# Final pass over node groups: the second layer norm's apply step moved from the vector engine to the scalar engine, with a longer software pipeline

A Trainium2 kernel in raw Bass, reviewed for correctness before it was run.

## The reference

~~~python
import numpy as np
import jax
import jax.numpy as jnp
def _softmax(x, axis=-1):
    return jax.nn.softmax(x, axis=axis)
def _gelu(x):
    return jax.nn.gelu(x, approximate=True)
def _silu(x):
    return jax.nn.silu(x)
def _sigmoid(x):
    return jax.nn.sigmoid(x)
def _layernorm(x, axis=-1, eps=1e-05):
    m = jnp.mean(x, axis=axis, keepdims=True)
    v = jnp.var(x, axis=axis, keepdims=True)
    return (x - m) / jnp.sqrt(v + eps)
def _scatter_add(tgt, idx, src, axis=0):
    return tgt.at[idx].add(src)
def _segment_sum(src, seg, n):
    return jax.ops.segment_sum(src, seg, n)
kernel_name = 'mk_gnn_resnorm_d2_gnn_r64_5e4c06'
def setup_inputs(seed: int=0):
    np.random.seed(seed)
    _w = jnp.asarray
    def _rec_inputs():
        import jax
        import jax.numpy as jnp
        _gk = jax.random.key(seed)
        x = -0.0002117 + 1 * jax.random.normal(jax.random.fold_in(_gk, 1), (50000, 128), jnp.float32)
        src = jax.random.randint(jax.random.fold_in(_gk, 2), (12500,), 0, 50000, jnp.int32)
        dst = jnp.minimum((50000 * jax.random.uniform(jax.random.fold_in(_gk, 3), (12500,)) ** 2.0).astype(jnp.int32), 49999)
        _o = jnp.argsort(dst, stable=True)
        src = src[_o]
        dst = dst[_o]
        edge_attr_128 = 5.93493e-05 + 1.00006 * jax.random.normal(jax.random.fold_in(_gk, 11), (12500, 128), jnp.float32)
        return (x, src, dst, edge_attr_128)
    x, src, dst, edge_attr_128 = _rec_inputs()
    def _L0_gnn_setup():
        import jax, jax.numpy as jnp
        import numpy as np
        N_NODES = 3125
        N_EDGES = 9375
        D = 128
        L = 3
        BN_EPS = 1e-05
        key = jax.random.key(seed)
        ks = jax.random.split(key, 8)
        x = jax.random.normal(ks[0], (N_NODES, D), dtype=jnp.float32)
        edge_index = jax.random.randint(ks[1], (2, N_EDGES), 0, N_NODES)
        edge_attr = jax.random.normal(ks[2], (N_EDGES, D), dtype=jnp.float32)
        W1 = jax.random.normal(ks[3], (L, D, 2 * D), dtype=jnp.float32) * (1.0 / np.sqrt(D))
        b1 = jnp.zeros((L, 2 * D), dtype=jnp.float32)
        gamma = jnp.ones((L, 2 * D), dtype=jnp.float32)
        beta = jnp.zeros((L, 2 * D), dtype=jnp.float32)
        W2 = jax.random.normal(ks[4], (L, 2 * D, D), dtype=jnp.float32) * (1.0 / np.sqrt(2 * D))
        b2 = jnp.zeros((L, D), dtype=jnp.float32)
        eps = jnp.zeros((L,), dtype=jnp.float32)
        lin_w = jax.random.normal(ks[5], ((L + 1) * D, D), dtype=jnp.float32) * (1.0 / np.sqrt((L + 1) * D))
        lin_b = jnp.zeros((D,), dtype=jnp.float32)
        return {'x': x, 'edge_index': edge_index, 'edge_attr': edge_attr, 'eps': eps, 'W1': W1, 'b1': b1, 'gamma': gamma, 'beta': beta, 'W2': W2, 'b2': b2, 'lin_w': lin_w, 'lin_b': lin_b}
    _L0_gnn_all = _L0_gnn_setup()
    _L0_gnn_in = {k: v for k, v in _L0_gnn_all.items() if k in ('eps', 'W1', 'b1', 'gamma', 'beta', 'W2', 'b2', 'lin_w', 'lin_b')}
    del _L0_gnn_all
    def _L1_gnn_setup():
        import jax, jax.numpy as jnp
        import numpy as np
        key = jax.random.key(seed)
        k1, k2, k3 = jax.random.split(key, 3)
        N, E, D_IN, D_OUT = (50000, 12500, 128, 128)
        x = jax.random.normal(k1, (N, D_IN), dtype=jnp.float32)
        edge_index = jax.random.randint(k2, (2, E), 0, N, dtype=jnp.int64)
        W = jax.random.normal(k3, (D_OUT, D_IN), dtype=jnp.float32) * (1.0 / np.sqrt(D_IN))
        return {'x': x, 'edge_index': edge_index, 'W': W}
    _L1_gnn_all = _L1_gnn_setup()
    _L1_gnn_in = {k: v for k, v in _L1_gnn_all.items() if k in ('W',)}
    del _L1_gnn_all
    return {'x': x, 'src': src, 'dst': dst, 'edge_attr_128': edge_attr_128, 'L0_gnn_eps': _L0_gnn_in['eps'], 'L0_gnn_W1': _L0_gnn_in['W1'], 'L0_gnn_b1': _L0_gnn_in['b1'], 'L0_gnn_gamma': _L0_gnn_in['gamma'], 'L0_gnn_beta': _L0_gnn_in['beta'], 'L0_gnn_W2': _L0_gnn_in['W2'], 'L0_gnn_b2': _L0_gnn_in['b2'], 'L0_gnn_lin_w': _L0_gnn_in['lin_w'], 'L0_gnn_lin_b': _L0_gnn_in['lin_b'], 'L1_gnn_W': _L1_gnn_in['W']}
def reference(x, src, dst, edge_attr_128, L0_gnn_eps, L0_gnn_W1, L0_gnn_b1, L0_gnn_gamma, L0_gnn_beta, L0_gnn_W2, L0_gnn_b2, L0_gnn_lin_w, L0_gnn_lin_b, L1_gnn_W):
    import jax
    import jax.numpy as jnp
    def _L0_gnn_ref(x, edge_index, edge_attr, eps, W1, b1, gamma, beta, W2, b2, lin_w, lin_b):
        import jax, jax.numpy as jnp
        import numpy as np
        N_NODES = 3125
        N_EDGES = 9375
        D = 128
        L = 3
        BN_EPS = 1e-05
        n = x.shape[0]
        src, dst = (edge_index[0], edge_index[1])
        h = x
        h_list = [x]
        for l in range(W1.shape[0]):
            msg = jax.nn.relu(h[src] + edge_attr)
            agg = jax.ops.segment_sum(msg, dst, num_segments=n)
            z = (1.0 + eps[l]) * h + agg
            u = z @ W1[l] + b1[l]
            mu = u.mean(axis=0)
            var = u.var(axis=0)
            u = gamma[l] * (u - mu) * jax.lax.rsqrt(var + BN_EPS) + beta[l]
            u = jax.nn.relu(u)
            h = jax.nn.relu(u @ W2[l] + b2[l])
            h_list.append(h)
        rep = jnp.concatenate(h_list, axis=1)
        return rep @ lin_w + lin_b
    def _L1_gnn_ref(x, edge_index, W):
        import jax, jax.numpy as jnp
        import numpy as np
        h = x @ W.T
        N = x.shape[0]
        src, dst = (edge_index[0], edge_index[1])
        agg = jax.ops.segment_sum(h[src], dst, num_segments=N)
        return agg + h
    edge_index = jnp.stack([src, dst])
    x = _layernorm(x + _L0_gnn_ref(x, edge_index, edge_attr_128, L0_gnn_eps, L0_gnn_W1, L0_gnn_b1, L0_gnn_gamma, L0_gnn_beta, L0_gnn_W2, L0_gnn_b2, L0_gnn_lin_w, L0_gnn_lin_b), axis=-1)
    x = _layernorm(x + _L1_gnn_ref(x, edge_index, L1_gnn_W), axis=-1)
    return x
_drawn_inputs = setup_inputs
def setup_inputs(seed=0):
    import zlib
    import numpy as np
    out = dict(_drawn_inputs(seed))
    spreads = {'L0_gnn_eps': (0.0, 0.8),
     'L0_gnn_b1': (0.0, 0.8),
     'L0_gnn_gamma': (1.0, 0.2),
     'L0_gnn_beta': (0.0, 0.1),
     'L0_gnn_b2': (0.0, 0.1),
     'L0_gnn_lin_b': (0.0, 0.1)}
    factors = {}
    for name, (base, spread) in spreads.items():
        noise = np.random.default_rng([zlib.crc32(name.encode()), seed]).standard_normal(out[name].shape)
        drawn = base * np.exp(spread * noise) if base else spread * noise
        out[name] = jnp.asarray(drawn.astype(out[name].dtype))
    for name, factor in factors.items():
        out[name] = (out[name] * factor).astype(out[name].dtype)
    return out
~~~

## The kernel before

This version passed the check below.

Parts that the change does not touch are left out, as marked.

~~~python
from contextlib import ExitStack
import concourse.bass as bass
from concourse import mybir
F32 = mybir.dt.float32
I32 = mybir.dt.int32
BF16 = mybir.dt.bfloat16
ALU = mybir.AluOpType
ACT = mybir.ActivationFunctionType
P = 128
D = 128
NODES = 50000
EDGES = 12500
LAYERS = 3
R = 4
GROUP = P * R
GROUPS = -(-NODES // GROUP)
PAIRS = GROUPS // 2
ROWS = GROUPS * GROUP
TAIL_P = (NODES - (GROUPS - 1) * GROUP) // R
TILES = -(-EDGES // P)
TAIL_E = EDGES - (TILES - 1) * P
CT = 7
CPAIRS = TILES // CT // 2
FAR = 1 << 20
INV_N = 1.0 / NODES
EPS = 1e-5
HALVES = ((0, 4), (4, 7))
BATCH_DMAS = 6
XS = GROUPS // (2 * CPAIRS)
X_LAG = 4
BN_STEPS = 14
def steps(eng, end):
    yield 0
    with eng.Fori(1, end) as i:
        yield i
def group_steps(eng, stages):
    def step(i, k):
        for do, lead in stages:
            t = k + lead
            if not isinstance(i, int) or 0 <= 2 * i + t < GROUPS:
                do(i + t // 2, t % 2)
    head, tail = 3, PAIRS - 1
    step(-1, 1)
    for s in range(2 * head):
        step(s // 2, s % 2)
    with eng.Fori(head, tail) as i:
        step(i, 0)
        step(i, 1)
    for s in range(2 * tail, 2 * tail + 6):
        step(s // 2, s % 2)
def gnn_kernel(nc, x, src, dst, edge_attr, eps, W1, b1, gamma, beta, W2, b2, lin_w, lin_b, Wc, out):
    ds = bass.ds
    H = [None] + [nc.dram_tensor(f"h{l}_rows", [GROUPS, P, R * D], F32).ap() for l in range(1, LAYERS + 1)]
    Z = nc.dram_tensor("z_rows", [GROUPS, P, R * D], F32).ap()
    HD = nc.dram_tensor("h_at_dst", [2 * CPAIRS, P, CT * D], F32).ap()
    GR = nc.dram_tensor("g_rows", [GROUPS, P, R * D], F32).ap()
    LAST = nc.dram_tensor("last_rows_dram", [1, TILES, D], F32).ap()
    H_flat = [x] + [h.rearrange("g p (r d) -> (g p r) d", r=R) for h in H[1:]]
    Z_flat = Z.rearrange("g p (r d) -> (g p r) d", r=R)
    GR_flat = GR.rearrange("g p (r d) -> (g p r) d", r=R)
    BODY = (GROUPS - 1) * GROUP
    x_groups = x[0:BODY, :].rearrange("(g p r) d -> g p r d", p=P, r=R)
    x_tail = x[BODY:NODES, :].rearrange("(p r) d -> p r d", r=R)
    out_groups = out[0:BODY, :].rearrange("(g p r) d -> g p (r d)", p=P, r=R)
    out_tail = out[BODY:NODES, :].rearrange("(p r) d -> p (r d)", r=R)
    ea_tiles = edge_attr[0:(TILES - 1) * P, :].rearrange("(t p) d -> p t d", p=P)
    with ExitStack() as ctx:
        def sb(name, shape, dt=F32):
            return ctx.enter_context(nc.sbuf_tensor(name, shape, dt))
        def sem(name):
            return ctx.enter_context(nc.semaphore(name))
        def sems(name, n=2):
            return [sem(f"{name}{k}") for k in range(n)]
        def bufs(name, shape, dt=F32):
            return [sb(f"{name}{k}", shape, dt) for k in range(2)]
        ident = sb("ident", [P, P])
        eq_all = sb("eq_all", [P, TILES * P], BF16)
        sel_all = sb("sel_all", [TILES, TILES * P], BF16)
        later = sb("later", [TILES, TILES], BF16)
        id_rows = sb("id_rows", [TILES, 3, P], I32)
        id_float = sb("id_float", [TILES, 4, P])
        same_next = sb("same_next", [TILES, P])
        dst_c = sb("dst_c", [P, TILES])
        rep_c = sb("rep_c", [P, TILES])
        src_i = sb("src_i", [P, TILES], I32)
        dst_i = sb("dst_i", [P, TILES], I32)
        put_i = sb("put_i", [P, TILES], I32)
        w1 = sb("w1", [P, 2 * D])
        w2 = sb("w2", [P, 2, D])
        lin = sb("lin", [P, LAYERS + 1, D])
        wc_in = sb("wc_in", [P, D])
        wcT = sb("wcT", [P, D])
        b2_bc = sb("b2_bc", [P, 1, D])
        linb_bc = sb("linb_bc", [P, 1, D])
        bn_in = sb("bn_in", [P, 3, 2])
        eps_in = sb("eps_in", [P, LAYERS])
        self_w = sb("self_w", [P, LAYERS])
        pair_end = sb("pair_end", [1, PAIRS], I32)
        pair_end_f = sb("pair_end_f", [1, PAIRS])
        first_dst = sb("first_dst", [1, 2 * CPAIRS])
        put_need_f = sb("put_need_f", [1, 2, PAIRS])
        put_need = sb("put_need", [1, 2, PAIRS], I32)
        reach = sb("reach", [1, 2 * CPAIRS], I32)
        gram = sb("gram", [P, D + 1])
        cross = sb("cross", [P, D + 1])
        zz = sb("zz", [P, D])
        zmean = sb("zmean", [P, 1])
        zw = sb("zw", [P, 2 * D])
        ones = sb("ones", [P, 1])
        eps_c = sb("eps_c", [P, 1])
        bn_mu = sb("bn_mu", [P, 2])
        bn_sq = sb("bn_sq", [P, 2])
        bn_var = sb("bn_var", [P, 2])
        bn_std = sb("bn_std", [P, 2])
        bn_scale = sb("bn_scale", [P, 2])
        bn_bias = sb("bn_bias", [P, 2])
        A = sb("A", [P, TILES, D])
        last_rows = sb("last_rows", [TILES, D])
        got = bufs("got", [P, CT, D])
        ea = bufs("ea", [P, CT, D])
        msg = bufs("msg", [P, CT, D])
        sel = bufs("sel", [P, CT * P])
        tot = bufs("tot", [P, CT, D])
        mix = bufs("mix", [P, CT, D + 2])
        get_ix = bufs("get_ix", [P, CT], I32)
        put_ix = bufs("put_ix", [P, CT], I32)
        estat = bufs("estat", [P, CT, 6])
        emv = bufs("emv", [P, CT, 2])
        estd = bufs("estd", [P, CT])
# ... lines 130 to 140 left out
        fmv = [sb(f"fmv{k}", [P, 2, R, 2]) for k in range(2)]
        fstd = [sb(f"fstd{k}", [P, 2, R]) for k in range(2)]
        fnm = [sb(f"fnm{k}", [P, 2, R]) for k in range(2)]
        fy = hsum
        fx2 = [t[:, 0:R, :] for t in msg]
        fx2T = z
        fg = hp
        fs = [t[:, 0:R * D].rearrange("p (r d) -> p r d", d=D) for t in sel]
        fo = [t[:, 0:R, :] for t in ea]
        psZ = ctx.enter_context(nc.psum_tensor("psZ", [P, 512], F32))
        psU = ctx.enter_context(nc.psum_tensor("psU", [P, 4, 512], F32))
        psH = [ctx.enter_context(nc.psum_tensor(f"psH{k}", [P, 512], F32)) for k in range(2)]
        psG = ctx.enter_context(nc.psum_tensor("psG", [P, 512], F32))
# ... lines 154 to 171 left out
        f_in = sems("f_in"); f_T = sems("f_T"); f_copied = sems("f_copied"); f_lin = sems("f_lin"); f_y = sems("f_y")
        f_stat = sem("f_stat"); f_rec = sem("f_rec"); f_var = sem("f_var"); f_std = sem("f_std"); f_norm = sem("f_norm"); f_norm2 = sem("f_norm2"); f_std2 = sem("f_std2"); f_rec2 = sem("f_rec2"); f_stat2 = sem("f_stat2"); f_var2 = sem("f_var2"); f_x2 = sems("f_x2")
        f_x2T = sems("f_x2T"); f_x2c = sems("f_x2c"); f_w = sems("f_w"); f_g = sems("f_g"); f_s = sems("f_s"); f_o = sems("f_o")
        f_stored = sems("f_stored"); e_out = sem("e_out"); e_stat = sem("e_stat"); e_var = sem("e_var"); e_std = sem("e_std"); e_rec = sem("e_rec"); e_nm = sem("e_nm"); bn_step = sem("bn_step"); out_done = sems("out_done")
        def plain(eng):
            eng.sem_inc(passed, 1)
        block = ctx.enter_context(nc.Block())
        @block.sync
        def _(sp):
# ... lines 181 to 194 left out
            def store_x(c, q):
                sp.wait_ge(x_scaled, c * XS + q + 1)
                sp.dma_start(Z[ds(c * XS + q, 1), :, :].rearrange("o p (r d) -> (o p) r d", r=R), xg[q][:, :, 0:D]).then_inc(z_built[q], 16)
            def pass_x(c, first=False, tail=False):
                for q in range(XS):
                    if q >= X_LAG:
# ... lines 201 to 207 left out
                    plain(sp)
                    if tail and q == XS - 1:
                        sp.dma_start(xg[q][0:TAIL_P, :, 0:D], x_tail).then_inc(x_in[q], 16)
                    else:
                        sp.dma_start(xg[q][:, :, 0:D], x_groups[ds(c * XS + q, 1), :, :, :].rearrange("o p r d -> (o p) r d")).then_inc(x_in[q], 16)
            def load_hd(l, j, k):
# ... lines 214 to 218 left out
            def load_ea(l, j, k, last=False):
# ... lines 220 to 222 left out
                if last:
                    sp.dma_start(ea[k][:, 0:CT - 1, :], ea_tiles[:, c:c + CT - 1, :]).then_inc(ea_in[k], 16)
                    sp.dma_start(ea[k][0:TAIL_E, CT - 1, :], edge_attr[(TILES - 1) * P:EDGES, :]).then_inc(ea_tail_in, 16)
                else:
                    sp.dma_start(ea[k][:, :, :], ea_tiles[:, ds(c, CT), :]).then_inc(ea_in[k], 16)
            def load_last_rows(l):
# ... lines 229 to 232 left out
                sp.dma_start(last_rows[:, :], LAST.rearrange("o t d -> (o t) d")).then_inc(last_in, 16)
            def h_group(y, g, to, done, tail=False):
                if y:
                    sp.dma_start(to, H[y][ds(g, 1), :, :].rearrange("o p (r d) -> (o p) r d", r=R)).then_inc(done, 16)
                elif tail:
                    sp.dma_start(to[0:TAIL_P], x_tail).then_inc(done, 16)
                else:
                    sp.dma_start(to, x_groups[ds(g, 1), :, :, :].rearrange("o p r d -> (o p) r d")).then_inc(done, 16)
            def load_rows(l, n, i):
# ... lines 242 to 262 left out
            for l in range(LAYERS):
# ... lines 264 to 279 left out
                if l == 0:
                    c = 2 * CPAIRS - 1
                    pass_x(c, tail=True)
                    for q in range(XS - X_LAG, XS):
                        store_x(c, q)
# ... lines 285 to 304 left out
            def load_f(i, k, last=False):
                if not isinstance(i, int) or i:
                    for half in range(2):
                        sp.wait_ge(f_T[half], 4 * i + 2 * k - 2)
                for y in range(LAYERS + 1):
                    h_group(y, 2 * i + k, fh[k][y], f_in[k], last and k == 1)
            def store_f(i, k, tail=False):
                sp.wait_ge(f_g[k], i + 1)
                sp.dma_start(GR[ds(2 * i + k, 1), :, :].rearrange("o p (r d) -> (o p) r d", r=R), fg[k][:, :, :]).then_inc(f_stored[k], 16)
                sp.wait_ge(f_s[k], i + 1)
                sp.dma_start(Z[ds(2 * i + k, 1), :, :].rearrange("o p (r d) -> (o p) r d", r=R), fs[k]).then_inc(f_stored[k], 16)
                sp.wait_ge(f_o[k], i + 1)
                if tail:
                    sp.dma_start(out_tail.rearrange("p (r d) -> p r d", r=R), fo[k][0:TAIL_P]).then_inc(f_stored[k], 16)
                else:
                    sp.dma_start(out_groups[ds(2 * i + k, 1), :, :].rearrange("o p (r d) -> (o p) r d", r=R), fo[k]).then_inc(f_stored[k], 16)
            for i in range(3):
                for k in range(2):
# ... lines 323 to 334 left out
            for k in range(2):
                store_f(PAIRS - 1, k, tail=k == 1)
            load_last_rows(LAYERS)
            for k in range(2):
                sp.wait_ge(f_stored[k], 48 * PAIRS)
            for j in steps(sp, CPAIRS):
                for k in range(2):
# ... lines 342 to 345 left out
        def _(pool):
# ... lines 347 to 385 left out
            def gather_src(l, j, k, rows):
                if l < LAYERS:
                    pool.wait_ge(hd_stored[k], 16 * CPAIRS * (l + 1))
                    pool.wait_ge(got_used[k], l * CPAIRS + j)
                else:
                    pool.wait_ge(tile_sum[k], l * CPAIRS + j)
                c = 2 * j + k
                stage(src_i, get_ix[k], c, staged_src, l * 2 * CPAIRS + c + 1)
                gather(rows, got[k], get_ix[k], src_in[k])
            def gather_dst(l, j, k, rows):
                c = 2 * j + k
                if l:
                    need = pool.value_load(reach[0:1, ds(c, 1)], min_val=16, max_val=16 * PAIRS)
                    for kk in range(2):
                        if l < LAYERS:
                            pool.wait_ge(z_stored[kk], need + 16 * PAIRS * (l - 1))
                        else:
                            pool.wait_ge(f_stored[kk], need * 3)
                    pool.wait_ge(got_used[k], l * CPAIRS)
                pool.wait_ge(hd_stored[k], 16 * (l * CPAIRS + j))
# ... lines 406 to 455 left out
            for k in range(2):
                pool.wait_ge(f_stored[k], 48 * PAIRS)
            gather_all_src(LAYERS, GR_flat)
            for j in steps(pool, CPAIRS):
# ... lines 460 to 468 left out
        def _(dve):
# ... lines 470 to 569 left out
                        dve.tensor_scalar(z_new[k][:, :, 0:D], hsum[k][:, :, :], 0.0, self_w[:, l + 1:l + 2], ALU.max, ALU.mult).then_inc(z_new_up[k], 1)
            dve.wait_ge(w_up, 16)
            after(dve.tensor_scalar(self_w[:, :], eps_in[:, :], 1.0, None, ALU.add))
            def mask_sel(c):
                part = sel_all[:, ds(c * 2 * CT * P, 2 * CT * P)].rearrange("j (t e) -> j t e", e=P)
                mask = later[:, ds(c * 2 * CT, 2 * CT)]
                dve.tensor_tensor(part, part, mask.unsqueeze(2).to_broadcast([TILES, 2 * CT, P]), ALU.mult).then_inc(sel_done, 1)
            for c in steps(dve, CPAIRS):
                mask_sel(c)
                scale_x(c)
            for l in range(LAYERS):
                done = [0]
                def step(ins):
                    ins.then_inc(bn_step, 1)
                    done[0] += 1
                    dve.wait_ge(bn_step, l * BN_STEPS + done[0])
                dve.wait_ge(weights_in, 16 * BATCH_DMAS * (l + 1))
                for j in steps(dve, CPAIRS - 1):
                    make_msg(l, j, 0)
                    if l == 0:
                        scale_x(CPAIRS + j)
                    make_msg(l, j, 1)
                make_msg(l, CPAIRS - 1, 0)
                if l == 0:
                    scale_x(2 * CPAIRS - 1)
                make_msg(l, CPAIRS - 1, 1, last=True)
                for j in steps(dve, CPAIRS):
                    for k in range(2):
                        make_total(l, j, k).then_inc(tot_up[k], 1)
                        make_mix(l, j, k)
                    for k in range(2):
                        add_cross(l, j, k)
                dve.wait_ge(cross_add, 2 * CPAIRS * (l + 1))
                dve.wait_ge(x_add, 2 * CPAIRS)
                dve.wait_ge(gram_add, PAIRS * l)
                step(dve.tensor_tensor(zz[:, :], gram[:, 0:D], cross[:, 0:D], ALU.add))
                step(dve.tensor_tensor(zmean[:, :], gram[:, D:D + 1], cross[:, D:D + 1], ALU.add))
                dve.wait_ge(cross_T, l + 1)
                step(dve.tensor_tensor(zz[:, :], zz[:, :], psZ[:, 0:D], ALU.add))
                step(dve.tensor_scalar(zmean[:, :], zmean[:, :], INV_N, None, ALU.mult))
                step(dve.memset(gram[:, :], 0.0))
                step(dve.memset(cross[:, :], 0.0))
                dve.tensor_scalar(zz[:, :], zz[:, :], INV_N, None, ALU.mult).then_inc(zz_up, 1)
                dve.wait_ge(zzw, l + 1)
                dve.tensor_tensor(zw[:, :], w1[:, :], psZ[:, 0:2 * D], ALU.mult).then_inc(zw_up, 1)
                dve.wait_ge(bn_sums, l + 1)
                step(dve.tensor_copy(bn_mu[:, :], psG[:, 2:4]))
                step(dve.tensor_tensor(bn_sq[:, :], bn_mu[:, :], bn_mu[:, :], ALU.mult))
                step(dve.tensor_tensor(bn_var[:, :], psG[:, 0:2], bn_sq[:, :], ALU.subtract))
                dve.tensor_scalar(bn_var[:, :], bn_var[:, :], 0.0, EPS, ALU.max, ALU.add).then_inc(bn_var_up, 1)
                dve.wait_ge(bn_std_up, l + 1)
                step(dve.reciprocal(bn_scale[:, :], bn_std[:, :]))
                step(dve.tensor_tensor(bn_scale[:, :], bn_scale[:, :], bn_in[:, 1, :], ALU.mult))
                step(dve.tensor_tensor(bn_mu[:, :], bn_mu[:, :], bn_in[:, 0, :], ALU.add))
                step(dve.tensor_tensor(bn_mu[:, :], bn_in[:, 0, :], bn_mu[:, :], ALU.subtract))
                step(dve.tensor_tensor(bn_mu[:, :], bn_mu[:, :], bn_scale[:, :], ALU.mult))
                dve.tensor_tensor(bn_bias[:, :], bn_mu[:, :], bn_in[:, 2, :], ALU.add).then_inc(bn_up, 1)
                assert done[0] == BN_STEPS
                for i in steps(dve, PAIRS):
                    finish_pair(l, l * PAIRS + i)
                    if l < LAYERS - 1:
                        add_gram(l * PAIRS + i)
            def layer_norm(i, k, half, src_t):
                stat, var = ((f_stat, f_var), (f_stat2, f_var2))[half]
                for r in range(R):
                    last = dve.bn_stats(fstat[k][:, half, r, :], src_t[:, r, :])
                last.then_inc(stat, 1)
                dve.wait_ge(stat, 2 * i + k + 1)
                dve.wait_ge((f_x2[k], f_o[k])[half], i)
                plain(dve)
                for r in range(R):
                    last = dve.bn_aggr(fmv[k][:, half, r, :], fstat[k][:, half, r, :])
                last.then_inc(var, 1)
            def finish_norm(i, k, half):
                std, rec, norm = ((f_std, f_rec, f_norm), (f_std2, f_rec2, f_norm2))[half]
                dve.wait_ge(std, 2 * i + k + 1)
                dve.reciprocal(fstd[k][:, half, :], fstd[k][:, half, :]).then_inc(rec, 1)
                dve.wait_ge(rec, 2 * i + k + 1)
                dve.scalar_tensor_tensor(fnm[k][:, half, :], fmv[k][:, half, :, 0], -1.0, fstd[k][:, half, :],
                                         ALU.mult, ALU.mult).then_inc(norm, 1)
            def normalize(i, k, half):
                dve.wait_ge((f_norm, f_norm2)[half], 2 * i + k + 1)
                src_t, dst_t, up = ((fy[k], fx2[k], f_x2[k]), (fs[k], fo[k], f_o[k]))[half]
                if half == 0:
                    dve.wait_ge(f_s[k], i)
                    dve.wait_ge(f_x2T[k], i)
                else:
                    dve.wait_ge(f_stored[k], 48 * i)
                for r in range(R):
                    last = dve.tensor_scalar(dst_t[:, r, :], src_t[:, r, :], fstd[k][:, half, r:r + 1], fnm[k][:, half, r:r + 1],
                                             ALU.mult, ALU.add)
                last.then_inc(up, 1)
            def front(i, k):
                dve.wait_ge(f_lin[k], i + 1)
                dve.wait_ge(f_x2[k], i)
                dve.tensor_tensor(fy[k][:, :, :], psU[:, k, :].rearrange("p (r d) -> p r d", d=D),
                                  linb_bc[:, :, :].to_broadcast([P, R, D]), ALU.add).then_inc(f_y[k], 1)
                dve.wait_ge(f_y[k], i + 1)
                layer_norm(i, k, 0, fy[k])
            def back(i, k):
                dve.wait_ge(f_w[k], i + 1)
                dve.wait_ge(f_stored[k], 48 * i)
                dve.tensor_tensor(fs[k], psH[k][:, :].rearrange("p (r d) -> p r d", d=D), fx2[k], ALU.add).then_inc(f_s[k], 1)
                dve.wait_ge(f_s[k], i + 1)
                layer_norm(i, k, 1, fs[k])
            def finish(i, k, half):
                finish_norm(i, k, half)
                normalize(i, k, half)
            group_steps(dve, ((back, -3), (lambda i, k: finish(i, k, 0), -1), (lambda i, k: finish(i, k, 1), -4), (front, 0)))
            def edge_stats(j, k):
                n = 2 * j + k
                if not (isinstance(j, int) and j == 0):
                    dve.wait_ge(e_out, n - 1)
                dve.wait_ge(carry_sum[k], LAYERS * CPAIRS + j + 1)
                for b, (lo, hi) in enumerate(HALVES):
                    last = dve.tensor_tensor(mix[k][:, lo:hi, 0:D], A[:, ds(n * CT + lo, hi - lo), :],
                                             psU[:, 2 * k + b, 0:(hi - lo) * D].rearrange("p (t d) -> p t d", d=D), ALU.add)
                last.then_inc(tot_up[k], 1)
                dve.wait_ge(tot_up[k], LAYERS * CPAIRS + j + 1)
                dve.wait_ge(hd_in[k], 16 * (LAYERS * CPAIRS + j + 1))
                dve.tensor_tensor(mix[k][:, :, 0:D], mix[k][:, :, 0:D], ea[k][:, :, :], ALU.add).then_inc(mix_up[k], 2)
                dve.wait_ge(mix_up[k], 2 * (LAYERS * CPAIRS + j + 1))
                for t in range(CT):
                    last = dve.bn_stats(estat[k][:, t, :], mix[k][:, t, 0:D])
                last.then_inc(e_stat, 1)
                dve.wait_ge(e_stat, n + 1)
                plain(dve)
                for t in range(CT):
                    last = dve.bn_aggr(emv[k][:, t, :], estat[k][:, t, :])
                last.then_inc(e_var, 1)
            def edge_norm(j, k):
                n = 2 * j + k
                dve.wait_ge(e_std, n + 1)
                dve.reciprocal(estd[k][:, :], estd[k][:, :]).then_inc(e_rec, 1)
                dve.wait_ge(e_rec, n + 1)
                dve.scalar_tensor_tensor(enm[k][:, :], emv[k][:, :, 0], -1.0, estd[k][:, :], ALU.mult, ALU.mult).then_inc(e_nm, 1)
                dve.wait_ge(e_nm, n + 1)
                dve.wait_ge(out_done[k], 16 * CT * j)
                for t in range(CT):
                    last = dve.tensor_scalar(msg[k][:, t, :], mix[k][:, t, 0:D], estd[k][:, t:t + 1], enm[k][:, t:t + 1], ALU.mult, ALU.add)
                last.then_inc(e_out, 1)
            edge_stats(0, 0)
            for j in steps(dve, CPAIRS - 1):
                edge_stats(j, 1)
                edge_norm(j, 0)
                edge_stats(j + 1, 0)
                edge_norm(j, 1)
            edge_stats(CPAIRS - 1, 1)
            edge_norm(CPAIRS - 1, 0)
            edge_norm(CPAIRS - 1, 1)
        @block.tensor
        def _(pe):
            pe.wait_ge(ident_up, 1)
            pe.wait_ge(ids_done, 1)
            for row in range(4):
                pe.transpose(psZ[:, row * P:row * P + TILES], id_float[:, row, :], ident[0:TILES, 0:TILES]).then_inc(ids_T, 1)
            pe.wait_ge(const_in, 48)
            pe.transpose(psG[:, 0:P], wc_in[:, :], ident[:, :]).then_inc(wcT_up, 1)
            pe.wait_ge(tables, 1)
            def gram_pair(n, tail):
                pe.wait_ge(gram_add, n)
                for k in range(2):
                    pe.wait_ge(z_new_up[k], n + 1)
                    parts = TAIL_P if tail and k == 1 else P
                    for r in range(R):
                        last = pe.matmul(psG[:, 0:D + 1], z_new[k][0:parts, r, 0:D], z_new[k][0:parts, r, 0:D + 1],
                                         start=k == 0 and r == 0, stop=k == 1 and r == R - 1)
                    last.then_inc(gram_up[k], 1)
            def x_gram_sums(c, tail=False):
                pe.wait_ge(x_add, c)
                for q in range(XS):
                    pe.wait_ge(x_scaled, c * XS + q + 1)
                    parts = TAIL_P if tail and q == XS - 1 else P
                    for r in range(R):
                        last = pe.matmul(psG[:, 0:D + 1], xg[q][0:parts, r, 0:D], xg[q][0:parts, r, 0:D + 1],
                                         start=q == 0 and r == 0, stop=q == XS - 1 and r == R - 1)
                    last.then_inc(x_used, 1)
            def tile_sums(l, j, k, final=False):
                n = l * CPAIRS + j
                if final:
                    pe.wait_ge(src_in[k], 16 * CT * (n + 1))
                else:
                    pe.wait_ge(msg_up[k], n + 1)
                pe.wait_ge(sel_up[k], l * 2 * CPAIRS + j + 1)
                pe.wait_ge(a_up[k], 2 * n)
                rows = got[k] if final else msg[k]
                for t in range(CT):
                    last = pe.matmul(psU[:, 2 * k + t // 4, (t % 4) * D:(t % 4 + 1) * D], sel[k][:, t * P:(t + 1) * P], rows[:, t, :],
                                     start=True, stop=True)
# ... lines 759 to 772 left out
            def transposes(n, k):
# ... lines 774 to 777 left out
                last.then_inc(z_T[k], 1)
            def up(n, k):
                pe.wait_ge(zT_up[k], n + 1)
                for c in range(2):
                    pe.wait_ge(v_up[k], 2 * n + c if c == 0 else 2 * n)
                    pe.matmul(psU[:, 2 * k + c, :], w1[:, c * D:(c + 1) * D], zT[k][:, :], start=True, stop=True).then_inc(u_up[k], 1)
            def down(n, k):
# ... lines 785 to 793 left out
            for l in range(LAYERS):
# ... lines 795 to 800 left out
                if l == 0:
                    x_gram_sums(2 * CPAIRS - 1, tail=True)
                tile_sums(l, CPAIRS - 1, 1)
                pe.wait_ge(last_in, 16 * (l + 1))
# ... lines 805 to 829 left out
                for i in steps(pe, PAIRS - 1):
                    m = l * PAIRS + i
                    up(m, 0)
                    transposes(m + 1, 0)
                    up(m, 1)
                    transposes(m + 1, 1)
                    down(m, 0)
# ... lines 837 to 839 left out
                m = l * PAIRS + PAIRS - 1
                up(m, 0)
                up(m, 1)
                down(m, 0)
                down(m, 1)
# ... lines 845 to 854 left out
            def linear(i, k):
                for half in range(2):
                    pe.wait_ge(f_copied[half], 4 * i + 2 * k + 2)
                pe.wait_ge(f_y[k], i)
                for r in range(R):
# ... lines 860 to 863 left out
            def transpose_x2(i, k):
                pe.wait_ge(f_x2[k], i + 1)
                pe.wait_ge(f_x2c[k], i)
                for r in range(R):
                    last = pe.transpose(psU[:, 2 + k, r * P:(r + 1) * P], fx2[k][:, r, :], ident[:, :])
                last.then_inc(f_x2T[k], 1)
            def convolve(i, k):
                pe.wait_ge(f_x2c[k], i + 1)
                pe.wait_ge(f_s[k], i)
                pe.wait_ge(f_g[k], i)
                for r in range(R):
                    last = pe.matmul(psH[k][:, r * D:(r + 1) * D], fx2T[k][:, r * P:(r + 1) * P], wcT[:, :], start=True, stop=True)
                last.then_inc(f_w[k], 1)
            group_steps(pe, ((transpose_h, 1), (transpose_x2, -2), (linear, 0), (convolve, -2)))
            for j in steps(pe, CPAIRS):
                for k in range(2):
                    tile_sums(LAYERS, j, k, final=True)
            pe.wait_ge(last_in, 16 * (LAYERS + 1))
            for k in range(2):
                pe.wait_ge(a_up[k], 2 * CPAIRS * (LAYERS + 1))
            for j in steps(pe, CPAIRS):
                for k in range(2):
                    pe.wait_ge(tot_up[k], LAYERS * CPAIRS + j)
                    carry_sums(LAYERS, j, k)
        @block.scalar
        def _(act):
            def edge_chunk(l, j, k):
                n = l * CPAIRS + j
                c = (2 * j + k) * CT
                act.wait_ge(tile_sum[k], n)
                act.wait_ge(carry_sum[k], l * CPAIRS)
                act.copy(sel[k][:, :], eq_all[:, ds(c * P, CT * P)]).then_inc(sel_up[k], 1)
                act.wait_ge(tile_sum[k], n + 1)
                for b, (lo, hi) in enumerate(HALVES):
                    act.copy(A[:, ds(c + lo, hi - lo), :], psU[:, 2 * k + b, 0:(hi - lo) * D].rearrange("p (t d) -> p t d", d=D)).then_inc(a_up[k], 1)
            def carry_chunk(l, j, k):
                act.wait_ge(sel_done, CPAIRS)
                act.wait_ge(tile_sum[k], (l + 1) * CPAIRS)
                act.wait_ge(carry_sum[k], l * CPAIRS + j)
                act.copy(sel[k][0:TILES, :], sel_all[:, ds((2 * j + k) * CT * P, CT * P)]).then_inc(sel_up[k], 1)
            def copy_z(n, k):
                act.wait_ge(z_T[k], n + 1)
                act.wait_ge(u_up[k], 2 * n)
                act.copy(zT[k][:, :], psZ[:, :]).then_inc(zT_up[k], 1)
            def relu_u(n, k):
                for c in range(2):
                    act.wait_ge(u_up[k], 2 * n + c + 1)
                    act.wait_ge(h_sum[k], n)
                    act.activation(vT[k][:, c, :], psU[:, 2 * k + c, :], ACT.Relu, bias=bn_bias[:, c:c + 1],
                                   scale=bn_scale[:, c:c + 1]).then_inc(v_up[k], 1)
            def relu_h(l, n, k):
                act.wait_ge(h_bias[k], n + 1)
                act.wait_ge(stored[k], 16 * n)
                act.activation(hp[k][:, :, :], hsum[k][:, :, :], ACT.Relu).then_inc(h_up[k], 1)
            act.wait_ge(tables, 1)
            for l in range(LAYERS):
                if l:
                    act.wait_ge(put_copied, 2 * CPAIRS * l)
                for j in steps(act, CPAIRS):
                    for k in range(2):
                        edge_chunk(l, j, k)
                for j in steps(act, CPAIRS):
                    for k in range(2):
                        carry_chunk(l, j, k)
                act.wait_ge(bn_var_up, l + 1)
                act.activation(bn_std[:, :], bn_var[:, :], ACT.Sqrt).then_inc(bn_std_up, 1)
                n = l * PAIRS
                copy_z(n, 0)
                copy_z(n, 1)
                act.wait_ge(bn_up, l + 1)
                for i in steps(act, PAIRS - 1):
                    m = l * PAIRS + i
                    for k in range(2):
                        relu_u(m, k)
                        copy_z(m + 1, k)
                    for k in range(2):
                        relu_h(l, m, k)
                for k in range(2):
                    relu_u(l * PAIRS + PAIRS - 1, k)
                for k in range(2):
                    relu_h(l, l * PAIRS + PAIRS - 1, k)
            def root(i, k, half):
                act.wait_ge((f_var, f_var2)[half], 2 * i + k + 1)
                act.activation(fstd[k][:, half, :], fmv[k][:, half, :, 1], ACT.Sqrt, bias=eps_c[:, :]).then_inc((f_std, f_std2)[half], 1)
            def copy_h(i, k):
                act.wait_ge(f_lin[k], i)
                for y in range(LAYERS + 1):
                    act.wait_ge(f_T[y % 2], 4 * i + 2 * k + y // 2 + 1)
                    act.copy(fT[k][:, 4 * y:4 * y + 4, :], (psZ, psG)[y % 2][:, :].rearrange("p (r d) -> p r d", d=D)).then_inc(f_copied[y % 2], 1)
            def copy_x2(i, k):
                act.wait_ge(f_x2T[k], i + 1)
                act.wait_ge(f_w[k], i)
                act.copy(fx2T[k][:, :], psU[:, 2 + k, :]).then_inc(f_x2c[k], 1)
            def copy_g(i, k):
                act.wait_ge(f_w[k], i + 1)
                act.wait_ge(f_s[k], i + 1)
                act.wait_ge(f_stored[k], 48 * i)
                act.copy(fg[k][:, :, :], psH[k][:, :].rearrange("p (r d) -> p r d", d=D)).then_inc(f_g[k], 1)
            group_steps(act, ((copy_h, 1), (lambda i, k: root(i, k, 0), -1), (lambda i, k: root(i, k, 1), -4), (copy_x2, -2),
                              (copy_g, -3)))
            for k in range(2):
                act.wait_ge(f_stored[k], 48 * PAIRS)
            for j in steps(act, CPAIRS):
                for k in range(2):
                    edge_chunk(LAYERS, j, k)
            for j in steps(act, CPAIRS):
                for k in range(2):
                    carry_chunk(LAYERS, j, k)
                    act.wait_ge(e_var, 2 * j + k + 1)
                    act.activation(estd[k][:, :], emv[k][:, :, 1], ACT.Sqrt, bias=eps_c[:, :]).then_inc(e_std, 1)
_INS = ["x", "src", "dst", "edge_attr_128", "L0_gnn_eps", "L0_gnn_W1", "L0_gnn_b1", "L0_gnn_gamma", "L0_gnn_beta",
        "L0_gnn_W2", "L0_gnn_b2", "L0_gnn_lin_w", "L0_gnn_lin_b", "L1_gnn_W"]
def kernel(**inputs):
    import numpy as _np
    import concourse.bacc as _bacc
    from concourse import mybir as _mybir
    from concourse.bass_utils import run_bass_kernel_spmd as _run
    nc = _bacc.Bacc("TRN2", target_bir_lowering=False, num_devices=1)
    arrays, args = {}, []
    for name in _INS:
        a = _np.ascontiguousarray(inputs[name])
        arrays[f"in_{name}"] = a
        args.append(nc.dram_tensor(f"in_{name}", a.shape, _mybir.dt.from_np(a.dtype), kind="ExternalInput").ap())
    result = nc.dram_tensor("out_rows", (NODES, D), F32, kind="ExternalOutput").ap()
    gnn_kernel(nc, *args, result)
    r = _run(nc, [arrays], core_ids=[0])
    return r.results[0]["out_rows"]
~~~

## The change

The final pass runs a software pipeline over 98 node groups, and the vector engine carries most of its elementwise work. The change moves the last step of the second layer norm, `fs * rstd - mean * rstd` into `fo`, to the scalar engine as four `Identity` activations with per-partition scale and bias. The vector engine keeps the statistics, the reciprocal and the negated mean. The new stage `normalize_out` runs five groups behind the front, so `group_steps` gets a prologue of four pairs and one more drain step.

~~~diff
--- before.py
+++ after.py
@@ -38,16 +38,16 @@
         for do, lead in stages:
             t = k + lead
             if not isinstance(i, int) or 0 <= 2 * i + t < GROUPS:
                 do(i + t // 2, t % 2)
-    head, tail = 3, PAIRS - 1
+    head, tail = 4, PAIRS - 1
     step(-1, 1)
     for s in range(2 * head):
         step(s // 2, s % 2)
     with eng.Fori(head, tail) as i:
         step(i, 0)
         step(i, 1)
-    for s in range(2 * tail, 2 * tail + 6):
+    for s in range(2 * tail, 2 * tail + 7):
         step(s // 2, s % 2)
 def gnn_kernel(nc, x, src, dst, edge_attr, eps, W1, b1, gamma, beta, W2, b2, lin_w, lin_b, Wc, out):
     ds = bass.ds
     H = [None] + [nc.dram_tensor(f"h{l}_rows", [GROUPS, P, R * D], F32).ap() for l in range(1, LAYERS + 1)]
@@ -646,20 +646,16 @@
                 dve.reciprocal(fstd[k][:, half, :], fstd[k][:, half, :]).then_inc(rec, 1)
                 dve.wait_ge(rec, 2 * i + k + 1)
                 dve.scalar_tensor_tensor(fnm[k][:, half, :], fmv[k][:, half, :, 0], -1.0, fstd[k][:, half, :],
                                          ALU.mult, ALU.mult).then_inc(norm, 1)
-            def normalize(i, k, half):
-                dve.wait_ge((f_norm, f_norm2)[half], 2 * i + k + 1)
-                src_t, dst_t, up = ((fy[k], fx2[k], f_x2[k]), (fs[k], fo[k], f_o[k]))[half]
-                if half == 0:
-                    dve.wait_ge(f_s[k], i)
-                    dve.wait_ge(f_x2T[k], i)
-                else:
-                    dve.wait_ge(f_stored[k], 48 * i)
+            def normalize(i, k):
+                dve.wait_ge(f_norm, 2 * i + k + 1)
+                dve.wait_ge(f_s[k], i)
+                dve.wait_ge(f_x2T[k], i)
                 for r in range(R):
-                    last = dve.tensor_scalar(dst_t[:, r, :], src_t[:, r, :], fstd[k][:, half, r:r + 1], fnm[k][:, half, r:r + 1],
+                    last = dve.tensor_scalar(fx2[k][:, r, :], fy[k][:, r, :], fstd[k][:, 0, r:r + 1], fnm[k][:, 0, r:r + 1],
                                              ALU.mult, ALU.add)
-                last.then_inc(up, 1)
+                last.then_inc(f_x2[k], 1)
             def front(i, k):
                 dve.wait_ge(f_lin[k], i + 1)
                 dve.wait_ge(f_x2[k], i)
                 dve.tensor_tensor(fy[k][:, :, :], psU[:, k, :].rearrange("p (r d) -> p r d", d=D),
@@ -671,12 +667,12 @@
                 dve.wait_ge(f_stored[k], 48 * i)
                 dve.tensor_tensor(fs[k], psH[k][:, :].rearrange("p (r d) -> p r d", d=D), fx2[k], ALU.add).then_inc(f_s[k], 1)
                 dve.wait_ge(f_s[k], i + 1)
                 layer_norm(i, k, 1, fs[k])
-            def finish(i, k, half):
-                finish_norm(i, k, half)
-                normalize(i, k, half)
-            group_steps(dve, ((back, -3), (lambda i, k: finish(i, k, 0), -1), (lambda i, k: finish(i, k, 1), -4), (front, 0)))
+            def finish(i, k):
+                finish_norm(i, k, 0)
+                normalize(i, k)
+            group_steps(dve, ((back, -3), (finish, -1), (lambda i, k: finish_norm(i, k, 1), -4), (front, 0)))
             def edge_stats(j, k):
                 n = 2 * j + k
                 if not (isinstance(j, int) and j == 0):
                     dve.wait_ge(e_out, n - 1)
@@ -949,8 +945,14 @@
                 act.wait_ge(f_lin[k], i)
                 for y in range(LAYERS + 1):
                     act.wait_ge(f_T[y % 2], 4 * i + 2 * k + y // 2 + 1)
                     act.copy(fT[k][:, 4 * y:4 * y + 4, :], (psZ, psG)[y % 2][:, :].rearrange("p (r d) -> p r d", d=D)).then_inc(f_copied[y % 2], 1)
+            def normalize_out(i, k):
+                act.wait_ge(f_norm2, 2 * i + k + 1)
+                act.wait_ge(f_stored[k], 48 * i)
+                for r in range(R):
+                    last = act.activation(fo[k][:, r, :], fs[k][:, r, :], ACT.Identity, bias=fnm[k][:, 1, r:r + 1], scale=fstd[k][:, 1, r:r + 1])
+                last.then_inc(f_o[k], 1)
             def copy_x2(i, k):
                 act.wait_ge(f_x2T[k], i + 1)
                 act.wait_ge(f_w[k], i)
                 act.copy(fx2T[k][:, :], psU[:, 2 + k, :]).then_inc(f_x2c[k], 1)
@@ -959,9 +961,9 @@
                 act.wait_ge(f_s[k], i + 1)
                 act.wait_ge(f_stored[k], 48 * i)
                 act.copy(fg[k][:, :, :], psH[k][:, :].rearrange("p (r d) -> p r d", d=D)).then_inc(f_g[k], 1)
             group_steps(act, ((copy_h, 1), (lambda i, k: root(i, k, 0), -1), (lambda i, k: root(i, k, 1), -4), (copy_x2, -2),
-                              (copy_g, -3)))
+                              (copy_g, -3), (normalize_out, -5)))
             for k in range(2):
                 act.wait_ge(f_stored[k], 48 * PAIRS)
             for j in steps(act, CPAIRS):
                 for k in range(2):
~~~

## The check

The check is the build for the chip, then a run in the instruction-level simulator with its race detector on. The run must end, and the outputs must be finite and agree with the reference within bounds. The ways it can end:

A. it passes
B. a data race: two accesses to the same memory (SBUF, PSUM or DRAM) that nothing orders, a PSUM bank conflict among them
C. a semaphore race: a wait that different increments can meet, or an increment or clear that is not ordered with a wait and can change what the wait sees
D. deadlock or hang: instructions wait on each other for ever, whether the build finds the cycle, the simulator stops, or the run times out
E. NaN or inf turns up in an output or on the way
F. wrong values: finite, but they differ from the reference by more than the check allows
G. a read of memory that was never written or still holds another tile's data, or an access out of bounds
H. the build refuses the kernel: no space, an operand or instruction that the hardware rules do not allow, or a check of the builder such as low-precision accumulation
I. the chip stops the program with an error

## The review, before the run

**Pipeline bounds: safe.** `GROUPS` is 98 and `PAIRS` is 49. The static prologue covers steps 0 to 7, `Fori(4, 48)` covers 8 to 95, and the drain covers 96 to 102. With lead -5 the loop handles groups 3 to 90 and the drain 91 to 97. With lead +1 the loop reaches at most group 96. The integer guard drops everything else, so each stage sees every group once.

**Counts on `f_o`.** The vector engine no longer increments it. `last.then_inc(f_o[k], 1)` in `normalize_out` is now the only source, once per pair and parity. `store_f` waits `f_o[k] >= i + 1` before issuing the third store, so `f_stored[k]` reaches 48·(i+1) only after `normalize_out(i, k)`.

**Who waits on `f_stored`, and where: least trust.** The scalar engine runs its stages in tuple order: `copy_h`, the two `root`s, `copy_x2`, `(copy_g, -3), (normalize_out, -5)`. The Trainium skill's PSUM page says the ScalarE queue is strict FIFO, so a blocked wait holds everything behind it. At step s it runs `copy_g` for group s-3 and then `normalize_out` for group s-5. Both groups have the same parity and are one pair apart.

At step 5, `step(2, 1)`:
- `copy_g` has t = -2, giving `copy_g(1, 0)`. It waits `f_s[0] >= 2` and `act.wait_ge(f_stored[k], 48 * i)`, which is `f_stored[0] >= 48`.
- `normalize_out` has t = -4, giving `normalize_out(0, 0)`, later in the same engine's program.
- `f_stored[0]` gets 16 from the `GR` store and 16 from the `Z` store of pair 0. The last 16 come from the output store, behind `sp.wait_ge(f_o[k], i + 1)`, which needs `f_o[0] >= 1`.
- Only `normalize_out(0, 0)` supplies that.

`f_stored[0]` therefore stops at 32. ScalarE waits for 48 ahead of the instruction that would allow it.

The cycle also closes through VectorE. `back(1, 0)` at step 5 waits `f_stored[0] >= 48` before producing the `f_s[0] >= 2` that `copy_g(1, 0)` needs.

The old code had no such cycle. `finish(…, 1)` produced `f_o` for group 0 on VectorE at step 4, before `back(1, 0)` at step 5, and did not wait behind `copy_g`. The extra prologue pair and drain step do not change the order inside a step.

**SP loads.** The middle of the SP loop is not shown. If it stores pair i-3 before loading pair i, `copy_h(3, 0)` at the same scalar step would also block on `f_o[0]`. That is another route to the same stop.

**Buffer ordering: safe if it ran.**
- `fs[k]` is rewritten by `back(i+1, k)` only after `f_stored[k] >= 48·(i+1)`, which follows `f_o`.
- `fo[k]` aliases `ea[k]`. The scalar write waits on `f_norm2`, after VectorE's earlier use of `ea`, and on `f_stored` for the previous store.
- `fstd` and `fnm`, half 1: `layer_norm` waits `f_o[k] >= i` before new statistics, and `root` and `finish_norm` follow it.
- `normalize_out` touches no PSUM.

**Operands and numerics: safe.** `Identity` with `[P, 1]` bias and scale has the same form as `relu_u`. The formula equals the removed `tensor_scalar` multiply-add.

**What shows first.** Nothing before step 5 reads unwritten data or races in the changed code. The three layers are unaffected. Group 0's statistics, root and `finish_norm` complete, and then ScalarE, VectorE and SP wait on each other.

A 1%, B 1%, C 1%, D 95%, E 0%, F 1%, G 0%, H 1%, I 0%.

Forecast: D.

## The result

The version deadlocked.

~~~text
DeadlockException: Deadlock detected!
simulate(): machine quiescent with 10 timeline(s) still parked — deadlock:
  core 0 I-1520: parked on SemWait { wait: SyncWait { sync_type: semaphore, id: 242, ant_name: Some("f_o0"), wait_mode: sem_ge_imm, wait_value: Some(1), wait_reg: None }, receive_overhead_ns: 0 }
  core 0 I-3284: parked on SemWait { wait: SyncWait { sync_type: semaphore, id: 244, ant_name: Some("f_stored0"), wait_mode: sem_ge_reg, wait_value: None, wait_reg: Some("Pool_tmp_3279") }, receive_overhead_ns: 8 }
  core 0 I-5007: parked on SemWait { wait: SyncWait { sync_type: semaphore, id: 244, ant_name: Some("f_stored0"), wait_mode: sem_ge_imm, wait_value: Some(48), wait_reg: None }, receive_overhead_ns: 7 }
  core 0 I-5009: parked on DeviceAcquire { device: Engine { engine: DVE, component: WAIT_STAGE }, role: OTHER, parts: DeviceParts { mask: 65535, mode: 0 } }
  core 0 I-5010: parked on DeviceAcquire { device: Engine { engine: DVE, component: WAIT_STAGE }, role: OTHER, parts: DeviceParts { mask: 65535, mode: 0 } }
  core 0 I-5011: parked on DeviceAcquire { device: Engine { engine: DVE, component: WAIT_STAGE }, role: OTHER, parts: DeviceParts { mask: 65535, mode: 0 } }
  core 0 I-5012: parked on DeviceAcquire { device: Engine { engine: DVE, component: WAIT_STAGE }, role: OTHER, parts: DeviceParts { mask: 65535, mode: 0 } }
  core 0 I-5015: parked on DeviceAcquire { device: Engine { engine: DVE, component: WAIT_STAGE }, role: OTHER, parts: DeviceParts { mask: 65535, mode: 0 } }
  core 0 I-7386: parked on SemWait { wait: SyncWait { sync_type: semaphore, id: 211, ant_name: Some("f_in1"), wait_mode: sem_ge_imm, wait_value: Some(256), wait_reg: None }, receive_overhead_ns: 12 }
  core 0 I-8608: parked on SemWait { wait: SyncWait { sync_type: semaphore, id: 240, ant_name: Some("f_s0"), wait_mode: sem_ge_imm, wait_value: Some(2), wait_reg: None }, receive_overhead_ns: 4 }
  Core 0: SP waits for ACT, ACT waits for DVE, DVE waits for SP.
  The program has branches, so an instruction said to be still to come may never run.
  Core 0: SP is stuck at I-1520 (DMACopy, kernel.py:320): f_o0 (Sem242) is 0 and must be >= 1. ACT I-8615 (Activation, kernel.py:953) would add 1, but comes 6 instructions after I-8608, where ACT is stuck; 5 more instructions would add to it.
  Core 0: ACT is stuck at I-8608 (EventSemaphore, just before kernel.py:963): f_s0 (Sem240) is 1 and must be >= 2. DVE I-5007 (TensorTensor, kernel.py:668) would add 1, but DVE is stuck at it; 4 more instructions would add to it.
[cut]
~~~

## The repair

A later version passed the same check. Against the failing version:

~~~diff
--- before.py
+++ after.py
@@ -33,26 +33,26 @@
     yield 0
     with eng.Fori(1, end) as i:
         yield i
 def group_steps(eng, stages):
     def step(i, k):
         for do, lead in stages:
             t = k + lead
             if not isinstance(i, int) or 0 <= 2 * i + t < GROUPS:
                 do(i + t // 2, t % 2)
-    head, tail = 4, PAIRS - 1
+    head, tail = 3, PAIRS - 1
     step(-1, 1)
     for s in range(2 * head):
         step(s // 2, s % 2)
     with eng.Fori(head, tail) as i:
         step(i, 0)
         step(i, 1)
-    for s in range(2 * tail, 2 * tail + 7):
+    for s in range(2 * tail, 2 * tail + 6):
         step(s // 2, s % 2)
 def gnn_kernel(nc, x, src, dst, edge_attr, eps, W1, b1, gamma, beta, W2, b2, lin_w, lin_b, Wc, out):
     ds = bass.ds
     H = [None] + [nc.dram_tensor(f"h{l}_rows", [GROUPS, P, R * D], F32).ap() for l in range(1, LAYERS + 1)]
     Z = nc.dram_tensor("z_rows", [GROUPS, P, R * D], F32).ap()
     HD = nc.dram_tensor("h_at_dst", [2 * CPAIRS, P, CT * D], F32).ap()
     GR = nc.dram_tensor("g_rows", [GROUPS, P, R * D], F32).ap()
     LAST = nc.dram_tensor("last_rows_dram", [1, TILES, D], F32).ap()
     H_flat = [x] + [h.rearrange("g p (r d) -> (g p r) d", r=R) for h in H[1:]]
@@ -623,61 +623,63 @@
                 step(dve.tensor_tensor(bn_mu[:, :], bn_mu[:, :], bn_in[:, 0, :], ALU.add))
                 step(dve.tensor_tensor(bn_mu[:, :], bn_in[:, 0, :], bn_mu[:, :], ALU.subtract))
                 step(dve.tensor_tensor(bn_mu[:, :], bn_mu[:, :], bn_scale[:, :], ALU.mult))
                 dve.tensor_tensor(bn_bias[:, :], bn_mu[:, :], bn_in[:, 2, :], ALU.add).then_inc(bn_up, 1)
                 assert done[0] == BN_STEPS
                 for i in steps(dve, PAIRS):
                     finish_pair(l, l * PAIRS + i)
                     if l < LAYERS - 1:
                         add_gram(l * PAIRS + i)
-            def layer_norm(i, k, half, src_t):
-                stat, var = ((f_stat, f_var), (f_stat2, f_var2))[half]
+            def rows_stat(i, k, half):
+                dve.wait_ge((f_y[k], f_s[k])[half], i + 1)
                 for r in range(R):
-                    last = dve.bn_stats(fstat[k][:, half, r, :], src_t[:, r, :])
-                last.then_inc(stat, 1)
-                dve.wait_ge(stat, 2 * i + k + 1)
+                    last = dve.bn_stats(fstat[k][:, half, r, :], (fy, fs)[half][k][:, r, :])
+                last.then_inc((f_stat, f_stat2)[half], 1)
+            def rows_aggregate(i, k, half):
+                dve.wait_ge((f_stat, f_stat2)[half], 2 * i + k + 1)
                 dve.wait_ge((f_x2[k], f_o[k])[half], i)
                 plain(dve)
                 for r in range(R):
                     last = dve.bn_aggr(fmv[k][:, half, r, :], fstat[k][:, half, r, :])
-                last.then_inc(var, 1)
-            def finish_norm(i, k, half):
-                std, rec, norm = ((f_std, f_rec, f_norm), (f_std2, f_rec2, f_norm2))[half]
-                dve.wait_ge(std, 2 * i + k + 1)
-                dve.reciprocal(fstd[k][:, half, :], fstd[k][:, half, :]).then_inc(rec, 1)
-                dve.wait_ge(rec, 2 * i + k + 1)
+                last.then_inc((f_var, f_var2)[half], 1)
+            def rows_rstd(i, k, half):
+                dve.wait_ge((f_std, f_std2)[half], 2 * i + k + 1)
+                dve.reciprocal(fstd[k][:, half, :], fstd[k][:, half, :]).then_inc((f_rec, f_rec2)[half], 1)
+            def rows_shift(i, k, half):
+                dve.wait_ge((f_rec, f_rec2)[half], 2 * i + k + 1)
                 dve.scalar_tensor_tensor(fnm[k][:, half, :], fmv[k][:, half, :, 0], -1.0, fstd[k][:, half, :],
-                                         ALU.mult, ALU.mult).then_inc(norm, 1)
-            def normalize(i, k):
-                dve.wait_ge(f_norm, 2 * i + k + 1)
-                dve.wait_ge(f_s[k], i)
-                dve.wait_ge(f_x2T[k], i)
+                                         ALU.mult, ALU.mult).then_inc((f_norm, f_norm2)[half], 1)
+            def normalize(i, k, half):
+                dve.wait_ge((f_norm, f_norm2)[half], 2 * i + k + 1)
+                src_t, dst_t, up = ((fy[k], fx2[k], f_x2[k]), (fs[k], fo[k], f_o[k]))[half]
+                if half == 0:
+                    dve.wait_ge(f_s[k], i)
+                    dve.wait_ge(f_x2T[k], i)
+                else:
+                    dve.wait_ge(f_stored[k], 48 * i)
                 for r in range(R):
-                    last = dve.tensor_scalar(fx2[k][:, r, :], fy[k][:, r, :], fstd[k][:, 0, r:r + 1], fnm[k][:, 0, r:r + 1],
+                    last = dve.tensor_scalar(dst_t[:, r, :], src_t[:, r, :], fstd[k][:, half, r:r + 1], fnm[k][:, half, r:r + 1],
                                              ALU.mult, ALU.add)
-                last.then_inc(f_x2[k], 1)
-            def front(i, k):
+                last.then_inc(up, 1)
+            def add_bias(i, k):
                 dve.wait_ge(f_lin[k], i + 1)
                 dve.wait_ge(f_x2[k], i)
                 dve.tensor_tensor(fy[k][:, :, :], psU[:, k, :].rearrange("p (r d) -> p r d", d=D),
                                   linb_bc[:, :, :].to_broadcast([P, R, D]), ALU.add).then_inc(f_y[k], 1)
-                dve.wait_ge(f_y[k], i + 1)
-                layer_norm(i, k, 0, fy[k])
-            def back(i, k):
+            def add_conv(i, k):
                 dve.wait_ge(f_w[k], i + 1)
                 dve.wait_ge(f_stored[k], 48 * i)
                 dve.tensor_tensor(fs[k], psH[k][:, :].rearrange("p (r d) -> p r d", d=D), fx2[k], ALU.add).then_inc(f_s[k], 1)
-                dve.wait_ge(f_s[k], i + 1)
-                layer_norm(i, k, 1, fs[k])
-            def finish(i, k):
-                finish_norm(i, k, 0)
-                normalize(i, k)
-            group_steps(dve, ((back, -3), (finish, -1), (lambda i, k: finish_norm(i, k, 1), -4), (front, 0)))
+            def of(do, half):
+                return lambda i, k: do(i, k, half)
+            group_steps(dve, ((of(rows_rstd, 0), -1), (add_conv, -3), (of(rows_shift, 0), -1), (of(rows_rstd, 1), -4),
+                              (of(rows_stat, 1), -3), (of(normalize, 0), -1), (of(rows_shift, 1), -4), (of(rows_aggregate, 1), -3),
+                              (add_bias, 0), (of(normalize, 1), -4), (of(rows_stat, 0), 0), (of(rows_aggregate, 0), 0)))
             def edge_stats(j, k):
                 n = 2 * j + k
                 if not (isinstance(j, int) and j == 0):
                     dve.wait_ge(e_out, n - 1)
                 dve.wait_ge(carry_sum[k], LAYERS * CPAIRS + j + 1)
                 for b, (lo, hi) in enumerate(HALVES):
                     last = dve.tensor_tensor(mix[k][:, lo:hi, 0:D], A[:, ds(n * CT + lo, hi - lo), :],
                                              psU[:, 2 * k + b, 0:(hi - lo) * D].rearrange("p (t d) -> p t d", d=D), ALU.add)
                 last.then_inc(tot_up[k], 1)
@@ -940,35 +942,29 @@
                     relu_h(l, l * PAIRS + PAIRS - 1, k)
             def root(i, k, half):
                 act.wait_ge((f_var, f_var2)[half], 2 * i + k + 1)
                 act.activation(fstd[k][:, half, :], fmv[k][:, half, :, 1], ACT.Sqrt, bias=eps_c[:, :]).then_inc((f_std, f_std2)[half], 1)
             def copy_h(i, k):
                 act.wait_ge(f_lin[k], i)
                 for y in range(LAYERS + 1):
                     act.wait_ge(f_T[y % 2], 4 * i + 2 * k + y // 2 + 1)
                     act.copy(fT[k][:, 4 * y:4 * y + 4, :], (psZ, psG)[y % 2][:, :].rearrange("p (r d) -> p r d", d=D)).then_inc(f_copied[y % 2], 1)
-            def normalize_out(i, k):
-                act.wait_ge(f_norm2, 2 * i + k + 1)
-                act.wait_ge(f_stored[k], 48 * i)
-                for r in range(R):
-                    last = act.activation(fo[k][:, r, :], fs[k][:, r, :], ACT.Identity, bias=fnm[k][:, 1, r:r + 1], scale=fstd[k][:, 1, r:r + 1])
-                last.then_inc(f_o[k], 1)
             def copy_x2(i, k):
                 act.wait_ge(f_x2T[k], i + 1)
                 act.wait_ge(f_w[k], i)
                 act.copy(fx2T[k][:, :], psU[:, 2 + k, :]).then_inc(f_x2c[k], 1)
             def copy_g(i, k):
                 act.wait_ge(f_w[k], i + 1)
                 act.wait_ge(f_s[k], i + 1)
                 act.wait_ge(f_stored[k], 48 * i)
                 act.copy(fg[k][:, :, :], psH[k][:, :].rearrange("p (r d) -> p r d", d=D)).then_inc(f_g[k], 1)
             group_steps(act, ((copy_h, 1), (lambda i, k: root(i, k, 0), -1), (lambda i, k: root(i, k, 1), -4), (copy_x2, -2),
-                              (copy_g, -3), (normalize_out, -5)))
+                              (copy_g, -3)))
             for k in range(2):
                 act.wait_ge(f_stored[k], 48 * PAIRS)
             for j in steps(act, CPAIRS):
                 for k in range(2):
                     edge_chunk(LAYERS, j, k)
             for j in steps(act, CPAIRS):
                 for k in range(2):
                     carry_chunk(LAYERS, j, k)
                     act.wait_ge(e_var, 2 * j + k + 1)
~~~

## Which parts matter

Each of these was run through the same check:

- only the part of the repair at lines 42 to 42 (from `head, tail = 4, PAIRS - 1`) of the failing version: deadlocked, as before
- only the part of the repair at lines 49 to 49 (from `for s in range(2 * tail, 2 * tail + 7):`) of the failing version: deadlocked, as before
- only the part of the repair at lines 949 to 965 (from `def normalize_out(i, k):`) of the failing version: deadlocked, as before
- the repair without its part at lines 42 to 42 (from `head, tail = 4, PAIRS - 1`) of the failing version: passed the check
- the repair without its part at lines 49 to 49 (from `for s in range(2 * tail, 2 * tail + 7):`) of the failing version: passed the check
- the repair without its part at lines 949 to 965 (from `def normalize_out(i, k):`) of the failing version: failed with a data race ("RaceCondition: Single-core race (core 0) / WRITE(ea0) without proper synchronization with prior op READ(ea0) that updates f_stored0 to 96, but this WRITE only waited on f_stored0 >= 48. The prior op is SDMA packets on HWDGE queue of SP (qSPDynamicHW) engines 0,1,2,3,4,5,6,7,8,9,10,11,12,13,14,15 (#1146 on engine 0). / Prior Instruction I-1569 :  SP DMACopy wait:S[f_o0]>=R[SP_tmp_1556] out=[dt.float32@out_rows_set:R[SP_tmp_1563][[512, 128], [1, 512]], R64[SP_bcreg1_lo:SP_bcreg1_hi]] in=[dt.float32@ea0_set:[[896, 128], [1, 512]], R64[SP_bcreg1_lo:SP_bcreg1")

## Why

The fault is where the new stage stands on the scalar engine: `(copy_g, -3), (normalize_out, -5)`. Stages run in tuple order, and each engine runs its program in order. At step s, `copy_g` handles group s-3 and then `normalize_out` handles group s-5. The two groups share a parity and are one pair apart, so they share `fs[k]`, `fg[k]` and `fo[k]`.

At step 5, for parity 0, the code order is as follows.

- **ACT:** `copy_g(1, 0)` comes first, and within it `act.wait_ge(f_s[k], i + 1)` precedes `act.wait_ge(f_stored[k], 48 * i)`. `normalize_out(0, 0)` comes after it and holds the first increment of `f_o[0]`; no other stage increments `f_o`.
- **DVE:** `back(1, 0)` is the first stage of the step. It waits `dve.wait_ge(f_stored[k], 48 * i)`, which is 48, and then its add supplies the second `f_s[0]`.
- **SP:** `store_f(0, 0)` issues the `GR` store, then the `Z` store, then waits `sp.wait_ge(f_o[k], i + 1)`, which is 1, before the output store.

The first two stores bring `f_stored[0]` to 32. The output store would bring it to 48, but it needs `f_o[0]` = 1. SP therefore waits for ACT's later `normalize_out(0, 0)`. ACT is held earlier, waiting for `f_s[0]` = 2 from DVE. DVE's add is held on `f_stored[0]` = 48 from SP.

The tool reports this cycle: "SP waits for ACT, ACT waits for DVE, DVE waits for SP". It gives `f_o0` as 0, `f_s0` as 1, and places the missing increment "6 instructions after I-8608, where ACT is stuck".

The other parked waits fit as followers. The `f_in1` wait of 256 equals four loads of 16 over four pairs, a load that SP has not completed. A Pool wait also needs `f_stored0`. No line that waits on `f_in` is printed; the Pool wait takes its count from a register, as `pool.wait_ge(f_stored[kk], need * 3)` does.

In the kernel before, DVE did the half-1 `finish` at lead -4. Group 0's `f_o` came at step 4, one step before `back(1, 0)` needed the store.

**What the repair does.** Two parts belong together:

- `normalize(i, k, half)` handles half 1 again on DVE, at `(of(normalize, 1), -4)`. This restores `f_o` one step early and removes the cycle itself.
- `normalize_out` and its stage are removed. Doing only this deadlocked, since no line is then left that increments `f_o`. Leaving it in, with the rest of the repair, gave a race on `ea0` instead of a deadlock.

That mixture has two writers of `fo[k]` and two increments of `f_o[k]` per pair. A store can then start, let through by the increments of the pair before, while the first writer of its own pair is still to come. The race belongs to the mixture and does not show that an ACT normalization must race.

This is a cure: the increment is now issued before the wait that depends on it, and no wait was dropped.

**What has nothing to do with it.** `head` and the drain range do not cause the stop: undoing each alone still deadlocked, and the repair without each passed. With no lead of -5, the seventh drain step does nothing. The split into `rows_stat`, `rows_aggregate`, `rows_rstd` and `rows_shift` is not needed either, because the kernel before passed without it.

**Not settled.** Placing `normalize_out` before `copy_g` in the tuple would cut this cycle, since `f_norm2` for group 0 comes at DVE step 4. That is not run. Whether it passes the race detector, or meets another block in the partly printed SP loop, is open.

## On a chip

The chip would hang too: the cycle is made of ordinary semaphore waits in three in-order instruction streams, and no timing can break it. The Trainium skill's page on debugging hangs lists an unsatisfiable set of semaphore waits as a cause of kernel hangs, and the PSUM page calls the ScalarE and VectorE queues strict FIFO. No chip run is shown.

## The review in hindsight

The review was right. The deciding step was to place two stages in ACT's program order at one step: "At step s it runs `copy_g` for group s-3 and then `normalize_out` for group s-5. Both groups have the same parity and are one pair apart." From there it counted `f_stored[0]` to 32 and named the right step and groups.

One flaw is which wait it took as the stopping one. Its list names `f_s[0] >= 2` first, yet it then says "ScalarE waits for 48 ahead of the instruction that would allow it". In `copy_g` the `f_s` wait stands before the `f_stored` wait, and the tool shows ACT parked on `f_s0`, which is 1 and must reach 2. The route the review gave second, "The cycle also closes through VectorE", is the one that stopped the run. Both waits lie ahead of `normalize_out(0, 0)`, so the verdict does not change.

It also raised, conditionally, a stop in `copy_h(3, 0)` on SP lines that are left out. ACT got past that call, which precedes `copy_g` in the same step, so that route did not occur.

## What to carry to other kernels

When a producer moves to another engine or a later stage of a software pipeline, list every wait that stands before it in its new engine's program, and check that none of them needs its own result through other engines. With two buffers per stage, the increment that lets a buffer be freed must stand, in its own engine's program, ahead of every wait there that depends, directly or through other engines, on that buffer's reuse by the group two later. If both fall in one step, the stage order inside the step decides which comes first. The extra drain step gives the last group its call at lead -5, but neither it nor the longer prologue changes that order, since `step` runs the same tuple everywhere; undoing either one alone still deadlocked.
